# Graph message-passing layer with layer normalisation, edge MLP and GRU update

A Trainium2 kernel in raw Bass, and a series of changes to it. Each change is traced through the code, then its result is given.

The first phase runs 14 batches of 7 tiles of 128 nodes: the sync queue loads `x` into `xt`, Vector computes the statistics, and Vector, GpSimd and Scalar share the normalisation into `xn`. Tensor transposes each tile, Scalar keeps the ReLU in `hT`, and the products with `w1_src` go through `stage` to `p_rows` in DRAM. The fast path then runs 125 chunks of five groups of 640 edges: GpSimd gathers rows of `p_rows`, Vector builds one-hot operands in `onehot` and `lhs`, and Tensor forms the pre-activations and the sums of the messages. A GRU update finishes 100 nodes per chunk behind the edge work, and a flag selects a general path when the destination windows do not fit. Each engine has its own queue, and the kernel's own semaphore increments and waits order the queues and the dependent instructions within one.

## The inputs

The reference program's inputs, by name, type and shape:

~~~text
x: float32 [12500, 128]
src: int32 [400000]
dst: int32 [400000]
edge_attr_32: float32 [400000, 32]
L0_gnn_w1: float32 [288, 128]
L0_gnn_b1: float32 [128]
L0_gnn_w2: float32 [128, 128]
L0_gnn_b2: float32 [128]
L0_gnn_w_ih: float32 [128, 384]
L0_gnn_b_ih: float32 [384]
L0_gnn_w_hh: float32 [128, 384]
L0_gnn_b_hh: float32 [384]
~~~

## The kernel

This version passes the check below. Parts that the changes do not touch are left out, as marked.

~~~python
from contextlib import ExitStack
import concourse.bass as bass
from concourse import mybir
ALU = mybir.AluOpType
ACT = mybir.ActivationFunctionType
AX = mybir.AxisListType
F32 = mybir.dt.float32
I32 = mybir.dt.int32
P = 128
EPS = 1e-05
N = 12500
NT = -(-N // P)
NPAD = NT * P
NB = 7
LOADS_AHEAD = 4
POOL_FROM = 1
ACT_FROM = 5
BATCHES = NT // NB
TAIL = N - (NT - 1) * P
assert BATCHES % 2 == 0 and BATCHES * NB == NT
E = 400000
T = 5
G = 5
GE = T * P
GROUPS = E // GE
CHUNKS = GROUPS // G
EVEN = CHUNKS // 16 * 16
TILES = GROUPS * T
assert CHUNKS * G * GE == E
ED = 32
WB = P - ED
W = WB - 1
BMAX = N - W
FN = N // CHUNKS
assert FN * CHUNKS == N
LAG = 2
LN = LAG * FN
SETS = ((0, 1, 2), (3, 4))
NSETS = len(SETS)
SET_OF = {s: k for k, members in enumerate(SETS) for s in members}
STARTS = {members[0]: k for k, members in enumerate(SETS)}
ENDS = {members[-1]: k for k, members in enumerate(SETS)}
ONEHOT_PLACE = (0, 1, 2, 0, 1)
AHEAD = 3
PGAP = P + 4
PICKED = 3
PICKS_DVE = ((0, 8), (32, 8), (64, 8), (96, 8))
PICKS_ACT = ((8, 24), (40, 24), (72, 24), (104, 24))
TURN_PICKS = tuple((d[0], d[1] + a[1]) for d, a in zip(PICKS_DVE, PICKS_ACT))
assert sorted(e for first, n in PICKS_DVE + PICKS_ACT for e in range(first, first + n)) == list(range(P))
IN_RANGE = "src holds node indices, 0 to N - 1"
BASE_IN_RANGE = "the window's base is a least node index, and a minimum holds it at BMAX"
D = 128
GATES = 3 * D
ROW = D + 4
def gather_tiles(s):
    return T - 1 if s == PICKED else T
def gnn_kernel(nc, x, src_cols, dst_cols, dst_rows, src_tiles, dst_tiles, ea_t, w1, b1, w2, b2, w_ih, b_ih, w_hh, b_hh, out):
    p_rows = nc.dram_tensor("p_rows", [NPAD, D], F32, kind="Internal").ap()
    base_f_dram = nc.dram_tensor("base_f_dram", [CHUNKS, NSETS], F32, kind="Internal").ap()
    base_i_dram = nc.dram_tensor("base_i_dram", [CHUNKS, NSETS], I32, kind="Internal").ap()
    q_rows = nc.dram_tensor("q_rows", [NPAD, D], F32, kind="Internal").ap()
    sum_rows = nc.dram_tensor("sum_rows", [NPAD, ROW], F32, kind="Internal").ap()
    with ExitStack() as ctx:
        def sb(name, shape, dt=F32):
            return ctx.enter_context(nc.sbuf_tensor(name, shape, dt))
        def sem(name):
            return ctx.enter_context(nc.semaphore(name))
        def sems(name, n):
            return [sem(f"{name}{i}") for i in range(n)]
        acc = sb("acc", [P, NPAD])
        xt = acc[:, :].rearrange("p (n f) -> p n f", f=D)
        hT = sb("hT", [P, NPAD])
        low = sb("low", [P, NPAD])
        deg = low[0:1, :]
        SW = NB * D
        stage = [low[:, k * SW:(k + 1) * SW].rearrange("p (n f) -> p n f", f=D) for k in range(2)]
        at = 2 * SW
        dst_nat = low[0:CHUNKS, at:at + G * GE].bitcast(I32)
        at += G * GE
        w1_src = low[:, at:at + D]
        at += D
        w2_sb = low[:, at:at + D]
# ... lines 84 to 155 left out
        ps = ctx.enter_context(nc.psum_tensor("ps", [P, 4096], F32))
# ... lines 157 to 166 left out
        xT_ps = [ps[:, k * 1024:k * 1024 + NB * D] for k in range(2)]
        p_ps = [ps[:, 2048 + k * 1024:2048 + k * 1024 + NB * D] for k in range(2)]
        setup_ps = ps[:, 0:512]
        violT_ps = ps[0:1, 1536:1536 + CHUNKS]
        w1_in, weights_in, bias_in, dst_in, dstn_in = (sem(n) for n in ("w1_in", "weights_in", "bias_in", "dst_in", "dstn_in"))
        ident_zeroed, consts_ready, ranges_ready, viol_ready, violT_ready, flag_ready = (sem(n) for n in (
            "ident_zeroed", "consts_ready", "ranges_ready", "viol_ready", "violT_ready", "flag_ready"))
        base_stored, base_bc_in, base_i_in, eps_set, dve_chain = (sem(n) for n in ("base_stored", "base_bc_in", "base_i_in", "eps_set", "dve_chain"))
        w2T_ready, w2T_copied, w2ih_ready, w2ih_copied = (sem(n) for n in ("w2T_ready", "w2T_copied", "w2ih_ready", "w2ih_copied"))
        pad_zeroed, x_tail_in = sem("pad_zeroed"), sem("x_tail_in")
        x_in = sems("x_in", 2)
        stats_done, aggr_done, std_ready, rstd_done, shift_ready = (sems(n, 2) for n in (
            "stats_done", "aggr_done", "std_ready", "rstd_done", "shift_ready"))
        scaled, xn_dve_ready, xn_pool_ready, xn_act_ready, xT_ready, hT_kept = (sems(n, 2) for n in (
            "scaled", "xn_dve_ready", "xn_pool_ready", "xn_act_ready", "xT_ready", "hT_kept"))
        p_ready, p_copied, p_stored = (sems(n, 2) for n in ("p_ready", "p_copied", "p_stored"))
        dst_rel_ready, ones_set, acc_zeroed, deg_zeroed, iota_kept = (sem(n) for n in (
            "dst_rel_ready", "ones_set", "acc_zeroed", "deg_zeroed", "iota_kept"))
        idx_in, ea_in, dst_row_in, rows_in = (sems(n, G) for n in ("idx_in", "ea_in", "dst_row_in", "rows_in"))
        onehot_ready, lhs_ready, pre_ready = (sems(n, G) for n in ("onehot_ready", "lhs_ready", "pre_ready"))
# ... lines 187 to 202 left out
        def wait(eng, s, value):
            if not (isinstance(value, int) and value <= 0):
                eng.wait_ge(s, value)
        def before(c, s, back):
            c2, s2 = (c, s - back) if s >= back else (c - 1, s - back + G)
            return None if isinstance(c, int) and c2 < 0 else (c2, s2)
        def after(c, s, ahead):
            return (c, s + ahead) if s + ahead < G else (c + 1, s + ahead - G)
        def exists(group):
            return group is not None and not (isinstance(group[0], int) and group[0] >= CHUNKS)
        def onehot_holder(c, s):
            return before(c, s, next(b for b in range(1, G + 1) if ONEHOT_PLACE[(s - b) % G] == ONEHOT_PLACE[s]))
        def set_before(c, k):
            c2, k2 = (c, k - 1) if k else (c - 1, NSETS - 1)
            return None if isinstance(c, int) and c2 < 0 else (c2, k2)
        def over_chunks(eng, body, first=0):
            for c in range(first, LAG + 2):
                body(c)
            with eng.Fori(LAG + 2, CHUNKS - 1) as c:
                body(c)
            body(CHUNKS - 1)
        def finishing(c):
            known = isinstance(c, int)
            return (c - LAG if not known or LAG <= c < CHUNKS else None, c - LAG - 1 if not known or c > LAG else None)
        def over_fin(eng, body):
            body(0)
            with eng.Fori(1, CHUNKS) as n:
                body(n)
        def choose(eng, fast, general):
            eng.wait_ge(flag_ready, 1)
            misfit = eng.value_load(flag_i[0:1, 0:1], min_val=0, max_val=1)
            with eng.If(misfit == 0):
                fast()
            with eng.Else():
                general()
        @block.sync
        def _(sp):
            def load_x(k, par):
                xv = x[0:(NT - 1) * P, :].rearrange("(n p) f -> p n f", p=P)
                sp.dma_start(xt[:, bass.ds(k * NB, NB), :], xv[:, bass.ds(k * NB, NB), :]).then_inc(x_in[par], 16)
            pv = p_rows.rearrange("(n p) f -> p n f", p=P)
            def store(i, par):
                sp.wait_ge(p_copied[par], i + 1)
                sp.dma_start(pv[:, bass.ds((i * 2 + par) * NB, NB), :], stage[par]).then_inc(p_stored[par], 16)
            def load_next(i, par):
                sp.wait_ge(x_in[par], i * 16)
                load_x(i * 2 + par, par)
            load_x(0, 0)
            load_x(1, 1)
            sp.dma_start(w1_src, w1[0:D, :]).then_inc(w1_in, 16)
            for i in range(1, LOADS_AHEAD):
                for par in range(2):
                    load_next(i, par)
            def load_indices(c, s):
                wait(sp, rows_in[s], c * (16 * gather_tiles(s)))
                sp.dma_start(idx[:, s, :], src_cols[bass.ds(c * (G * P) + s * P, P), :]).then_inc(idx_in[s], 16)
            for s in range(G):
                load_indices(0, s)
            sp.wait_ge(pad_zeroed, 1)
            sp.dma_start(xt[0:TAIL, NT - 1, :], x[(NT - 1) * P:N, :]).then_inc(x_tail_in, 16)
            turns = BATCHES // 2 - LOADS_AHEAD
            with sp.Fori(0, turns - 1) as i:
                for par in range(2):
                    load_next(i + LOADS_AHEAD, par)
                    store(i, par)
            i = turns - 1
            load_next(i + LOADS_AHEAD, 0)
            store(i, 0)
            k = BATCHES - 1
            sp.wait_ge(x_in[1], k // 2 * 16)
            xv = x[0:(NT - 1) * P, :].rearrange("(n p) f -> p n f", p=P)
            sp.dma_start(xt[:, k * NB:NT - 1, :], xv[:, k * NB:NT - 1, :]).then_inc(x_in[1], 16)
            store(i, 1)
            store(turns + 0, 0)
            store(turns + 0, 1)
            store(turns + 1, 0)
            store(turns + 1, 1)
            store(turns + 2, 0)
            store(turns + 2, 1)
            store(turns + 3, 0)
            store(turns + 3, 1)
            for first, last in ((0, EVEN), (EVEN, CHUNKS)):
                sp.dma_start(dst_nat[first:last, :], dst_rows[first:last, :]).then_inc(dstn_in, 16)
            sp.dma_start(w1_dst[:], w1[D:2 * D, :]).then_inc(weights_in, 16)
            sp.dma_start(rhs[WB:P, :, :], w1[2 * D:2 * D + ED, :].unsqueeze(1).to_broadcast([ED, NSETS, D])).then_inc(weights_in, 16)
            sp.dma_start(rhs[W:WB, :, :], b1.unsqueeze(0).unsqueeze(0).to_broadcast([1, NSETS, D])).then_inc(weights_in, 16)
            sp.dma_start(w2_sb, w2).then_inc(weights_in, 16)
            sp.dma_start(wih_sb, w_ih).then_inc(weights_in, 16)
            sp.dma_start(w1_keep[:], w1[0:D, :]).then_inc(weights_in, 16)
            sp.dma_start(whh_sb[:], w_hh).then_inc(weights_in, 16)
            nodes_of = src_tiles.rearrange("(c k) p -> c k p", k=G * T)[:, PICKED * T + T - 1, :]
            def load_picks(c, s):
                wait(sp, picked_act, (c - 1) * len(TURN_PICKS) + s + 1)
                wait(sp, picked_dve, (c - 1) * len(TURN_PICKS) + s + 1)
                first, n = TURN_PICKS[s]
                sp.dma_start(picks[:, first:first + n], nodes_of[bass.ds(c, 1), first:first + n]).then_inc(pick_in[s], 16)
            def load_destinations(c):
                wait(sp, dst_rel_ready, c)
                sp.dma_start(dst_int[:], dst_cols[:, bass.ds(c * (G * T), G * T)]).then_inc(dst_in, 16)
            def load_group(c, s):
                wait(sp, lhs_ready[s], c)
                sp.dma_start(dst_row[:, s, :], dst_rows[bass.ds(c, 1), s * GE:(s + 1) * GE].to_broadcast([WB, GE])).then_inc(dst_row_in[s], 16)
                wait(sp, pre_ready[s], c)
                sp.dma_start(lhs[WB:P, s, :, 0:P],
                             ea_t[:, bass.ds(c * (G * GE) + s * GE, GE)].rearrange("f (t p) -> f t p", t=T)).then_inc(ea_in[s], 16)
            def chunk(c):
# ... lines 309 to 318 left out
            def fast():
# ... lines 320 to 325 left out
                for par in range(2):
                    sp.wait_ge(p_stored[par], BATCHES // 2 * 16)
                    sp.wait_ge(xT_ready[par], BATCHES // 2)
                sp.wait_ge(ranges_ready, 1)
                sp.wait_ge(w2ih_copied, 2)
                sp.dma_start(deg[0:1, 0:N], acc[0:1, 0:N]).then_inc(deg_zeroed, 16)
                over_chunks(sp, chunk)
            def general():
# ... lines 334 to 339 left out
                with sp.Fori(0, TILES) as t:
                    sp.wait_ge(g_scattered, t * 16 + 16)
                    sp.dma_start(g_src, src_tiles[bass.ds(t, 1), :].rearrange("o p -> p o")).then_inc(g_src_in, 16)
                    sp.dma_start(g_dst, dst_tiles[bass.ds(t, 1), :].rearrange("o p -> p o")).then_inc(g_dst_in, 16)
                    sp.dma_start(lhs[WB:P, 0, 0, 0:P], ea_t[:, bass.ds(t * P, P)]).then_inc(g_ea_in, 16)
                sp.wait_ge(g_scattered, TILES * 16 + 16)
                def load_sums(j):
                    wait(sp, g_sumsT_ready, j)
                    sp.dma_start(g_sum, sum_rows[bass.ds(j * P, P), :]).then_inc(g_sums_in, 16)
                load_sums(0)
                with sp.Fori(1, NT) as j:
                    load_sums(j)
            choose(sp, fast, general)
        @block.gpsimd
        def _(pool):
            nc.gpsimd.memset(ident[:], 0.0).then_inc(ident_zeroed, 1)
            nc.gpsimd.memset(xt[:, NT - 1, :], 0.0).then_inc(pad_zeroed, 1)
            nc.gpsimd.iota(iota_w[:], [[1, W]], base=0, channel_multiplier=0, allow_small_or_imprecise_dtypes=True)
            nc.gpsimd.iota(iota_p[:], [[1, 1]], base=0, channel_multiplier=1, allow_small_or_imprecise_dtypes=True)
            nc.gpsimd.iota(floor_c[:], [[1, 1]], base=-FN, channel_multiplier=FN, allow_small_or_imprecise_dtypes=True)
            pool.wait_ge(ident_zeroed, 1)
            nc.gpsimd.affine_select(out=ident[:], in_=ident[:], compare_op=ALU.not_equal, fill=1.0, base=0,
                                    pattern=[[-1, P]], channel_multiplier=1).then_inc(consts_ready, 1)
            def normalise(i, par, first):
                pool.wait_ge(shift_ready[par], i + 1)
                if not first:
                    pool.wait_ge(xT_ready[par], i)
                k = ACT_FROM - POOL_FROM
                xr = acc[:, bass.ds((i * 2 + par) * (NB * D) + POOL_FROM * D, k * D)].rearrange("p (n f) -> p n f", f=D)
                y = xn[par][:, POOL_FROM * D:ACT_FROM * D].rearrange("p (n f) -> p n f", f=D)
                scale, offset = (v[:, par, POOL_FROM:ACT_FROM].unsqueeze(2).to_broadcast([P, k, D]) for v in (rstd, shift))
                nc.gpsimd.tensor_tensor(y, xr, scale, ALU.mult).then_inc(scaled[par], 1)
                pool.wait_ge(scaled[par], i + 1)
                nc.gpsimd.tensor_tensor(y, y, offset, ALU.add).then_inc(xn_pool_ready[par], 1)
            for par in range(2):
                normalise(0, par, True)
# ... lines 376 to 378 left out
            for par in range(2):
                pool.wait_ge(p_stored[par], BATCHES // 2 * 16)
            arrived_reg = pool.alloc_register("indices_arrived")
            def chunk(c):
# ... lines 383 to 386 left out
                for s in range(G):
                    pool.wait_ge(p_stored[1], BATCHES // 2 * 16)
                    pool.wait_ge(idx_in[s], arrived)
                    wait(pool, seg_ready[s], c)
                    for t in range(gather_tiles(s)):
                        pool.indirect_dma_start(
# ... lines 393 to 395 left out
            def general():
                for s in range(G):
                    pool.wait_ge(rows_in[s], 16 * gather_tiles(s))
                nc.gpsimd.memset(g_zero, 0.0).then_inc(g_zeroed, 1)
                nc.gpsimd.memset(g_one, 1.0).then_inc(g_zeroed, 1)
                nc.gpsimd.memset(g_earlier, 1.0).then_inc(g_zeroed, 1)
                pool.wait_ge(g_zeroed, 3)
                nc.gpsimd.affine_select(out=g_earlier, in_=g_earlier, compare_op=ALU.is_gt, fill=0.0, base=0,
                                        pattern=[[-1, P]], channel_multiplier=1).then_inc(g_mask_set, 1)
                pool.wait_ge(g_q_stored, NT * 16)
                pool.dma_start(sum_rows.rearrange("(n p) f -> p n f", p=P),
                               g_zero.unsqueeze(1).to_broadcast([P, NT, ROW])).then_inc(g_scattered, 16)
                arrived = pool.alloc_register("tile_arrived")
                with pool.Fori(0, TILES) as t:
                    pool.reg_add(arrived, t * 16, 16)
                    pool.wait_ge(p_stored[1], BATCHES // 2 * 16)
                    pool.wait_ge(g_src_in, arrived)
                    pool.wait_ge(g_dst_in, arrived)
                    pool.wait_ge(g_scattered, arrived)
                    for gathered, (buffer, table, index) in zip(g_gathered, ((g_p, p_rows, g_src), (g_q, q_rows, g_dst), (g_sum, sum_rows, g_dst))):
                        pool.indirect_dma_start(out=buffer, out_offset=None, in_=table[:, :],
                                                in_offset=bass.IndirectOffsetOnAxis(ap=index, axis=0)).then_inc(gathered, 16)
                    pool.reg_add(arrived, t, 1)
                    pool.wait_ge(flag_ready, 1)
                    pool.wait_ge(g_new_ready, arrived)
                    pool.indirect_dma_start(out=sum_rows[:, :], out_offset=bass.IndirectOffsetOnAxis(ap=g_out_idx, axis=0),
                                            in_=g_new, in_offset=None, bounds_check=NPAD - 1,
# ... lines 423 to 425 left out
        def _(act):
# ... lines 427 to 431 left out
            def deviation(i, par):
                act.wait_ge(aggr_done[par], i + 1)
                nc.scalar.activation(std[:, par, :], mv[:, par, :, 1], ACT.Sqrt, bias=eps_col[:]).then_inc(std_ready[par], 1)
            def normalise(i, par, first):
                act.wait_ge(shift_ready[par], i + 1)
                if not first:
                    act.wait_ge(xT_ready[par], i)
                for t in range(ACT_FROM, NB):
                    last = nc.scalar.activation(xn[par][:, t * D:(t + 1) * D],
                                                acc[:, bass.ds((i * 2 + par) * (NB * D) + t * D, D)], ACT.Identity,
                                                bias=shift[:, par, t:t + 1], scale=rstd[:, par, t:t + 1])
                last.then_inc(xn_act_ready[par], 1)
            def relu_tiles(i, par):
                act.wait_ge(xT_ready[par], i + 1)
                nc.scalar.activation(hT[:, bass.ds((i * 2 + par) * (NB * D), NB * D)], xT_ps[par], ACT.Relu).then_inc(hT_kept[par], 1)
            def copy_products(i, par, first):
                act.wait_ge(p_ready[par], i + 1)
                if not first:
                    act.wait_ge(p_stored[par], i * 16)
                nc.scalar.copy(stage[par].rearrange("p n f -> p (n f)"), p_ps[par]).then_inc(p_copied[par], 1)
            def turn(i, first):
                deviation(i, 1)
                normalise(i, 0, False)
                relu_tiles(i - 1, 1)
# ... lines 456 to 493 left out
            for par in range(2):
                act.wait_ge(hT_kept[par], BATCHES // 2)
            def copy_window(c, k):
                b = nc.values_load(base_i[0:1, bass.ds(c * NSETS + k, 1)], (mybir.EngineType.Activation,), min_val=0, max_val=BMAX,
                                   skip_runtime_bounds_check_because=BASE_IN_RANGE)
                old = set_before(c, k)
                if old:
                    act.wait_ge(q_ready[old[1]], old[0] + 1)
                nc.scalar.copy(h_win[:], hT[:, bass.ds(b, W)]).then_inc(h_win_ready[k], 1)
            def copy_q(c, k):
                act.wait_ge(q_ready[k], c + 1)
                wait(act, pre_ready[SETS[k][-1]], c)
                nc.scalar.copy(rhs[0:W, k, :], q_ps).then_inc(rhs_ready[k], 1)
            def wait_picks(c, s):
                act.wait_ge(pick_in[s], c * 16 + 16)
                wait(act, pre_ready[PICKED], c)
            def load_picks(c, s):
                first, n = PICKS_ACT[s]
                _, nodes = nc.values_load_multi_w_load_instructions(
                    picks[0:1, first:first + n], (mybir.EngineType.Activation,),
                    min_val=0, max_val=N - 1, skip_runtime_bounds_check_because=IN_RANGE)
                return nodes
            def pick_columns(c, s, nodes):
                for e, node in enumerate(nodes, PICKS_ACT[s][0]):
                    last = nc.scalar.copy(picked[:, e:e + 1], hT[:, bass.ds(node, 1)])
                last.then_inc(picked_act, 1)
            def relu_message(c, s):
                act.wait_ge(summed[s], c + 1)
                m = rows[:, s, 0:gather_tiles(s), :]
                nc.scalar.activation(m, m, ACT.Relu).then_inc(message_ready[s], 1)
                if s == PICKED:
                    nc.scalar.activation(rows[:, s, T - 1, :], pre_ps[s % 2][:, (T - 1) * D:GE], ACT.Relu).then_inc(message_ready[s], 1)
            def load_x_fin(n):
                wait(act, out_ready, n)
                act.dma_start(x_fin[:], x[bass.ds(n * FN, FN), :]).then_inc(x_fin_in, 16)
            def gate_activations(n):
                act.wait_ge(gates_ready, n + 1)
                wait(act, upd_ready, n)
                for g in range(2):
                    last = nc.scalar.activation(rz[:, g, :], gate_ps[:, g, :], ACT.Sigmoid, bias=brz_col[:, g:g + 1])
                last.then_inc(rz_ready, 1)
            def candidate(n):
                act.wait_ge(n_pre_ready, n + 1)
                nc.scalar.activation(cand[:], cand[:], ACT.Tanh, bias=bih_col[:, 2:3]).then_inc(cand_ready, 1)
            def store(n):
                act.wait_ge(out_ready, n + 1)
                act.dma_start(out[bass.ds(n * FN, FN), :], out_fin[:]).then_inc(stored, 16)
# ... lines 541 to 563 left out
            def chunk(c):
                for s in range(G):
                    step(c, s)
            def fin(n):
                load_x_fin(n)
                gate_activations(n)
                candidate(n)
                store(n)
# ... lines 572 to 594 left out
            def general():
                for s in range(G):
                    act.wait_ge(rows_in[s], 16 * gather_tiles(s))
                def q_tile(j):
                    wait(act, g_q_ready, j)
                    nc.scalar.copy(g_bc, hT[:, bass.ds(j * P, P)]).then_inc(g_h_ready, 1)
                    wait(act, g_q_stored, j * 16)
                    act.wait_ge(g_q_ready, j + 1)
                    nc.scalar.copy(g_q, seg_ps[:, 0:D]).then_inc(g_q_copied, 1)
# ... lines 604 to 606 left out
                with act.Fori(0, TILES) as t:
                    act.wait_ge(g_summed, t + 1)
                    nc.scalar.activation(g_p, g_p, ACT.Relu).then_inc(g_message_ready, 1)
                with act.Fori(0, NT) as j:
                    act.wait_ge(g_sumsT_ready, j + 1)
# ... lines 612 to 615 left out
            choose(act, fast, general)
        @block.vector
        def _(dve):
            chain = [0]
            def link(ins):
                chain[0] += 1
                ins.then_inc(dve_chain, 1)
                dve.wait_ge(dve_chain, chain[0])
            nc.vector.memset(eps_col[:], EPS).then_inc(eps_set, 1)
            nc.vector.memset(lhs[2 * ED:WB, :, :, 0:P], 1.0).then_inc(ones_set, 1)
            turn_reg = dve.alloc_register("turn")
            def statistics(i, par, first):
                turn = 1
                if not first:
                    dve.reg_add(turn_reg, i, 1)
                    turn = turn_reg
                dve.wait_ge(x_in[par], i * 16 + 16)
                for t in range(NB):
                    last = nc.vector.bn_stats(stats[:, par, t, :], acc[:, bass.ds((i * 2 + par) * (NB * D) + t * D, D)])
                last.then_inc(stats_done[par], 1)
                dve.wait_ge(eps_set, 1)
                dve.wait_ge(stats_done[par], turn)
                for t in range(NB):
                    last = nc.vector.bn_aggr(mv[:, par, t, :], stats[:, par, t, :])
                last.then_inc(aggr_done[par], 1)
            def scales(i, par, first):
                if not first:
                    dve.wait_ge(xn_pool_ready[par], i)
                dve.wait_ge(std_ready[par], i + 1)
                nc.vector.reciprocal(rstd[:, par, :], std[:, par, :]).then_inc(rstd_done[par], 1)
                dve.wait_ge(rstd_done[par], i + 1)
                nc.vector.scalar_tensor_tensor(out=shift[:, par, :], in0=mv[:, par, :, 0], scalar=-1.0, in1=rstd[:, par, :],
                                               op0=ALU.mult, op1=ALU.mult).then_inc(shift_ready[par], 1)
            def normalise(i, par, first):
                if not first:
                    dve.wait_ge(xT_ready[par], i)
                for t in range(POOL_FROM):
                    last = nc.vector.tensor_scalar(xn[par][:, t * D:(t + 1) * D],
                                                   acc[:, bass.ds((i * 2 + par) * (NB * D) + t * D, D)],
                                                   mv[:, par, t, 0:1], rstd[:, par, t:t + 1], ALU.subtract, ALU.mult)
                last.then_inc(xn_dve_ready[par], 1)
# ... lines 657 to 663 left out
            scales(1, 0, False)
            with dve.Fori(1, BATCHES // 2 - 1) as i:
                statistics(i, 1, False)
                normalise(i, 0, False)
                scales(i, 1, False)
                statistics(i + 1, 0, False)
                normalise(i, 1, False)
                scales(i + 1, 0, False)
            i = BATCHES // 2 - 1
            dve.wait_ge(x_tail_in, 16)
            statistics(i, 1, False)
            normalise(i, 0, False)
            scales(i, 1, False)
            normalise(i, 1, False)
            for par in range(2):
                dve.wait_ge(xT_ready[par], BATCHES // 2)
            nc.vector.memset(acc[:, 0:N], 0.0).then_inc(acc_zeroed, 1)
            dve.wait_ge(bias_in, 48)
            nc.vector.tensor_tensor(brz_col[:], bih_col[:, 0:2], bhh_col[:, 0:2], ALU.add)
            dve.wait_ge(hT_kept[0], BATCHES // 2)
            dve.wait_ge(consts_ready, 1)
            nc.vector.tensor_copy(iota_ps, iota_w[:]).then_inc(iota_kept, 1)
# ... lines 686 to 697 left out
            dve.wait_ge(consts_ready, 1)
            link(nc.vector.tensor_tensor(viol[0:CHUNKS, 1:2], floor_c[0:CHUNKS, :], viol[0:CHUNKS, 1:2], ALU.subtract))
            nc.vector.tensor_tensor(viol[0:CHUNKS, 2:3], viol[0:CHUNKS, 0:1], viol[0:CHUNKS, 1:2], ALU.max).then_inc(viol_ready, 1)
            dve.wait_ge(violT_ready, 1)
            link(nc.vector.tensor_reduce(flag_f[:], violT_ps, AX.X, ALU.max))
            nc.vector.tensor_scalar(flag_i[:], flag_f[:], 0.0, None, ALU.is_gt).then_inc(flag_ready, 1)
            dve.wait_ge(base_bc_in, 16)
            dve.wait_ge(base_i_in, 16)
            nc.vector.tensor_scalar(node_at[:], base_bc[:], iota_p[:], None, ALU.add).then_inc(ones_set, 1)
            dve.wait_ge(ones_set, 2)
            dve.wait_ge(iota_kept, 1)
            def relative(c):
                dve.wait_ge(dst_in, c * 16 + 16)
                wait(dve, onehot_ready[G - 1], c)
                for k, members in enumerate(SETS):
                    tiles = slice(members[0] * T, (members[-1] + 1) * T)
                    last = nc.vector.tensor_scalar(dst_rel[:, tiles], dst_int[:, tiles], base_bc[:, bass.ds(c * NSETS + k, 1)], None,
                                                   ALU.subtract)
                last.then_inc(dst_rel_ready, 1)
            def build_onehot(c, s):
                user = onehot_holder(c, s)
                if user:
                    dve.wait_ge(seg_ready[user[1]], user[0] + 1)
                dve.wait_ge(dst_rel_ready, c + 1)
                nc.vector.tensor_tensor(onehot[:, ONEHOT_PLACE[s], :, 0:W],
                                        dst_rel[:, s * T:(s + 1) * T].unsqueeze(2).to_broadcast([P, T, W]),
                                        iota_ps.unsqueeze(1).to_broadcast([P, T, W]), ALU.is_equal).then_inc(onehot_ready[s], 1)
            def build_lhs(c, s):
                dve.wait_ge(dst_row_in[s], c * 16 + 16)
                wait(dve, pre_ready[s], c)
                wait(dve, counted[SET_OF[s]], c)
                nc.vector.tensor_scalar(lhs[0:W, s, :, 0:P], dst_row[0:W, s, :].rearrange("w (t p) -> w t p", t=T),
                                        node_at[0:W, bass.ds(c * NSETS + SET_OF[s], 1)], 0.0, ALU.is_equal, ALU.add,
                                        accum_out=count[0:W, s:s + 1]).then_inc(lhs_ready[s], 1)
            def sum_counts(c, k):
                members = SETS[k]
                for s in members:
                    dve.wait_ge(lhs_ready[s], c + 1)
                wait(dve, seg_ready[members[-1]], c)
                nc.vector.tensor_reduce(set_count[0:W, k:k + 1], count[0:W, members[0]:members[-1] + 1], AX.X, ALU.add).then_inc(counted[k], 1)
            def wait_picks(c, s):
                dve.wait_ge(pick_in[s], c * 16 + 16)
                wait(dve, pre_ready[PICKED], c)
            def load_picks(c, s):
                first, n = PICKS_DVE[s]
                _, nodes = nc.values_load_multi_w_load_instructions(
                    picks[0:1, first:first + n], (mybir.EngineType.DVE,),
                    min_val=0, max_val=N - 1, skip_runtime_bounds_check_because=IN_RANGE)
                return nodes
            def pick_columns(c, s, nodes):
                for e, node in enumerate(nodes, PICKS_DVE[s][0]):
                    last = nc.vector.tensor_copy(picked[:, e:e + 1], hT[:, bass.ds(node, 1)])
                last.then_inc(picked_dve, 1)
            def add_pre(c, s):
                k = gather_tiles(s)
                dve.wait_ge(pre_ready[s], c + 1)
                dve.wait_ge(rows_in[s], c * (16 * k) + 16 * k)
                r = rows[:, s, 0:k, :].rearrange("p t f -> p (t f)")
                nc.vector.tensor_tensor(r, r, pre_ps[s % 2][:, 0:k * D], ALU.add).then_inc(summed[s], 1)
# ... lines 757 to 767 left out
            def candidate_pre(n):
                dve.wait_ge(rz_ready, n + 1)
                nc.vector.scalar_tensor_tensor(out=upd[:], in0=gate_ps[:, 3, :], scalar=bhh_col[:, 2:3], in1=rz[:, 0, :],
                                               op0=ALU.add, op1=ALU.mult).then_inc(fin_chain, 1)
                dve.wait_ge(fin_chain, n * 3 + 1)
                nc.vector.tensor_tensor(cand[:], upd[:], gate_ps[:, 2, :], ALU.add).then_inc(n_pre_ready, 1)
# ... lines 774 to 781 left out
            def residual(n):
                dve.wait_ge(back_ready, n + 1)
                dve.wait_ge(x_fin_in, n * 16 + 16)
                wait(dve, stored, n * 16)
                nc.vector.tensor_tensor(out_fin[:], x_fin[:], back_ps, ALU.add).then_inc(out_ready, 1)
# ... lines 787 to 817 left out
            def chunk(c):
                for s in range(G):
                    step(c, s)
            def fin(n):
                candidate_pre(n)
                update(n)
                residual(n)
            def finish_last():
# ... lines 826 to 831 left out
                dve.wait_ge(cand_ready, n + 1)
                nc.vector.tensor_tensor(last_upd, hT[:, N - LN:N], last_cand, ALU.subtract).then_inc(fin_chain, 1)
                dve.wait_ge(rz_ready, n + 2)
                dve.wait_ge(fin_chain, n * 3 + 2)
# ... lines 836 to 855 left out
            def general():
                dve.wait_ge(g_mask_set, 1)
                dve.wait_ge(g_q_stored, NT * 16)
                nc.vector.memset(g_new, 0.0)
                with dve.Fori(0, TILES) as t:
                    step = [0]
                    steps = 8
                    def then(ins):
                        step[0] += 1
                        ins.then_inc(g_chain, 1)
                        dve.wait_ge(g_chain, t * steps + step[0])
# ... lines 867 to 889 left out
        def _(pe):
            pe.wait_ge(consts_ready, 1)
            pe.wait_ge(w1_in, 16)
            def transpose_rows(i, par, first):
                pe.wait_ge(xn_dve_ready[par], i + 1)
                pe.wait_ge(xn_pool_ready[par], i + 1)
                pe.wait_ge(xn_act_ready[par], i + 1)
                if not first:
                    pe.wait_ge(hT_kept[par], i)
                for t in range(NB):
                    last = nc.tensor.transpose(xT_ps[par][:, t * D:(t + 1) * D], xn[par][:, t * D:(t + 1) * D], ident[:])
                last.then_inc(xT_ready[par], 1)
            def products(i, par, first):
                pe.wait_ge(hT_kept[par], i + 1)
                if not first:
                    pe.wait_ge(p_copied[par], i)
                for t in range(NB):
                    last = nc.tensor.matmul(p_ps[par][:, t * D:(t + 1) * D], hT[:, (i * 2 + par) * (NB * D) + t * D:(i * 2 + par) * (NB * D) + (t + 1) * D], w1_src,
                                            start=True, stop=True)
                last.then_inc(p_ready[par], 1)
            transpose_rows(0, 0, True)
            transpose_rows(0, 1, True)
            products(0, 0, True)
            transpose_rows(1, 0, False)
            products(0, 1, True)
            for i in range(1, BATCHES // 2 - 1):
                transpose_rows(i, 1, False)
                products(i, 0, False)
# ... lines 918 to 923 left out
            for par in range(2):
                pe.wait_ge(hT_kept[par], BATCHES // 2)
                pe.wait_ge(p_copied[par], BATCHES // 2)
            pe.wait_ge(viol_ready, 1)
            nc.tensor.transpose(violT_ps, viol[0:CHUNKS, 2:3], ident[0:CHUNKS, 0:CHUNKS]).then_inc(violT_ready, 1)
            pe.wait_ge(weights_in, 16 * 7)
            nc.tensor.transpose(setup_ps[:, 0:D], w2_sb, ident[:]).then_inc(w2T_ready, 1)
            pe.wait_ge(w2T_copied, 1)
            nc.tensor.matmul(setup_ps[:, 0:GATES], w2T, wih_sb, start=True, stop=True).then_inc(w2ih_ready, 1)
            pe.wait_ge(w2ih_copied, 1)
            pe.wait_ge(bias_in, 48)
            nc.tensor.matmul(setup_ps[0:1, 0:GATES], b2_col[:], wih_sb, start=True, stop=True).then_inc(w2ih_ready, 1)
            pe.wait_ge(w2ih_copied, 2)
            def window_product(c, k):
                old = set_before(c, k)
                if old:
                    pe.wait_ge(rhs_ready[old[1]], old[0] + 1)
                pe.wait_ge(h_win_ready[k], c + 1)
                nc.tensor.matmul(q_ps, h_win[:], w1_dst[:], start=True, stop=True).then_inc(q_ready[k], 1)
            def pre_activation(c, s):
                old = before(c, s, {0: 1, 1: 3}.get(s, 2))
                if old and old[1] == PICKED:
                    pe.wait_ge(message_ready[PICKED], old[0] * 2 + 2)
                elif old:
                    pe.wait_ge(summed[old[1]], old[0] + 1)
# ... lines 949 to 961 left out
            def segment_sums(c, s):
                k = SET_OF[s]
                pe.wait_ge(onehot_ready[s], c + 1)
                pe.wait_ge(message_ready[s], c * 2 + 2 if s == PICKED else c + 1)
                old = set_before(c, k)
                if s in STARTS and old:
# ... lines 968 to 976 left out
            def gates(n):
# ... lines 978 to 980 left out
                for g in range(3):
# ... lines 982 to 984 left out
                    if g < 2:
                        nc.tensor.matmul(gate_ps[:, g, :], whh_sb[:, cols], h, start=False, stop=True)
                nc.tensor.matmul(gate_ps[:, 3, :], whh_sb[:, 2 * D:3 * D], h, start=True, stop=True).then_inc(gates_ready, 1)
            def back(n):
                pe.wait_ge(upd_ready, n + 1)
                nc.tensor.transpose(back_ps, upd[:], ident[:]).then_inc(back_ready, 1)
            def step(c, s):
                n, ending = finishing(c)
# ... lines 993 to 1007 left out
            def chunk(c):
                for s in range(G):
                    step(c, s)
            def fin(n):
                gates(n)
                back(n)
# ... lines 1014 to 1044 left out
            def general():
                pe.wait_ge(g_zeroed, 3)
                pe.wait_ge(g_b1_in, 16)
                def q_tile(j):
                    pe.wait_ge(g_h_ready, j + 1)
                    wait(pe, g_q_copied, j)
                    nc.tensor.matmul(seg_ps[:, 0:D], g_bc, w1_dst[:], start=True, stop=False)
                    nc.tensor.matmul(seg_ps[:, 0:D], g_one, g_b1, start=False, stop=True).then_inc(g_q_ready, 1)
                q_tile(0)
                with pe.Fori(1, NT) as j:
                    q_tile(j)
                with pe.Fori(0, TILES) as t:
                    pe.wait_ge(g_bc_ready, t + 1)
                    nc.tensor.transpose(g_dst_ps, g_bc, ident[:]).then_inc(g_bcT_ready, 1)
                    pe.wait_ge(g_ea_in, t * 16 + 16)
                    nc.tensor.matmul(pre_ps[0][:, 0:D], lhs[WB:P, 0, 0, 0:P], rhs[WB:P, 0, :], start=True,
                                     stop=True).then_inc(g_pre_ready, 1)
                    pe.wait_ge(g_message_ready, t + 1)
                    nc.tensor.matmul(seg_ps[:, 0:D], g_eq, g_p, start=True, stop=True).then_inc(g_seg_ready, 1)
                def transpose_sums(j):
                    pe.wait_ge(g_sums_in, j * 16 + 16)
                    wait(pe, g_sumsT_kept, j)
                    nc.tensor.transpose(seg_ps[:, 0:P], g_sum[:, 0:D], ident[:])
                    nc.tensor.transpose(gate_ps1, g_sum[:, D:D + 1], ident[:]).then_inc(g_sumsT_ready, 1)
                transpose_sums(0)
                with pe.Fori(1, NT) as j:
                    transpose_sums(j)
                pe.wait_ge(g_sumsT_kept, NT)
                over_fin(pe, fin)
            choose(pe, fast, general)
_OUTS = [((N, D), "float32")]
def kernel(**inputs):
    import numpy as _np
    import concourse.bacc as _bacc
    from concourse import mybir as _mybir
    from concourse.bass_utils import run_bass_kernel_spmd as _run
    src = _np.asarray(inputs["src"])
    dst = _np.asarray(inputs["dst"])
    w = {k: _np.ascontiguousarray(inputs["L0_gnn_" + k]) for k in ("w1", "b1", "w2", "b2", "w_ih", "b_ih", "w_hh", "b_hh")}
    for k in ("b_ih", "b_hh"):
        w[k] = _np.ascontiguousarray(w[k].reshape(3, D).T)
    laid = {
        "x": _np.ascontiguousarray(inputs["x"]),
        "src_cols": _np.ascontiguousarray(src.reshape(GROUPS, T, P).transpose(0, 2, 1).reshape(GROUPS * P, T)),
        "dst_cols": _np.ascontiguousarray(dst.reshape(GROUPS * T, P).T),
        "dst_rows": _np.ascontiguousarray(dst.reshape(CHUNKS, G * GE)),
        "src_tiles": _np.ascontiguousarray(src.reshape(TILES, P)),
        "dst_tiles": _np.ascontiguousarray(dst.reshape(TILES, P)),
        "ea_t": _np.ascontiguousarray(_np.asarray(inputs["edge_attr_32"]).T),
        **w,
    }
    nc = _bacc.Bacc("TRN2", target_bir_lowering=False, num_devices=1)
    arrays, args = {}, []
    for name, a in laid.items():
        arrays[f"in_{name}_dram"] = a
        args.append(nc.dram_tensor(f"in_{name}_dram", a.shape, _mybir.dt.from_np(a.dtype), kind="ExternalInput").ap())
    for i, (shape, dtype) in enumerate(_OUTS):
        dt = _mybir.dt.from_np(_np.dtype(dtype))
        args.append(nc.dram_tensor(f"out_{i}_dram", shape, dt, kind="ExternalOutput").ap())
# ... lines 1104 to 1107 left out
~~~

## The check

Each version is built for the chip and then run in the instruction-level simulator with its race detector on. The run must end, and the outputs must be finite and agree with the reference within bounds. A version can fail by a data race (a PSUM bank conflict among them), a semaphore race, a deadlock, NaN or inf, wrong values, a read of memory that it has not written, or a refusal by the build. The simulator fills memory that was never written with NaN and refuses most reads of bytes that still belong to an earlier tile.

## Change 1, to the kernel above

~~~diff
--- before.py
+++ after.py
@@ -357,7 +357,8 @@
             nc.gpsimd.iota(iota_w[:], [[1, W]], base=0, channel_multiplier=0, allow_small_or_imprecise_dtypes=True)
             nc.gpsimd.iota(iota_p[:], [[1, 1]], base=0, channel_multiplier=1, allow_small_or_imprecise_dtypes=True)
             nc.gpsimd.iota(floor_c[:], [[1, 1]], base=-FN, channel_multiplier=FN, allow_small_or_imprecise_dtypes=True)
-            pool.wait_ge(ident_zeroed, 1)
+            nc.gpsimd.memset(lhs[2 * ED:WB, :, :, 0:P], 1.0).then_inc(ident_zeroed, 1)
+            pool.wait_ge(ident_zeroed, 2)
             nc.gpsimd.affine_select(out=ident[:], in_=ident[:], compare_op=ALU.not_equal, fill=1.0, base=0,
                                     pattern=[[-1, P]], channel_multiplier=1).then_inc(consts_ready, 1)
             def normalise(i, par, first):
@@ -622,7 +623,6 @@
                 ins.then_inc(dve_chain, 1)
                 dve.wait_ge(dve_chain, chain[0])
             nc.vector.memset(eps_col[:], EPS).then_inc(eps_set, 1)
-            nc.vector.memset(lhs[2 * ED:WB, :, :, 0:P], 1.0).then_inc(ones_set, 1)
             turn_reg = dve.alloc_register("turn")
             def statistics(i, par, first):
                 turn = 1
@@ -704,7 +704,7 @@
             dve.wait_ge(base_bc_in, 16)
             dve.wait_ge(base_i_in, 16)
             nc.vector.tensor_scalar(node_at[:], base_bc[:], iota_p[:], None, ALU.add).then_inc(ones_set, 1)
-            dve.wait_ge(ones_set, 2)
+            dve.wait_ge(ones_set, 1)
             dve.wait_ge(iota_kept, 1)
             def relative(c):
                 dve.wait_ge(dst_in, c * 16 + 16)
~~~

The change moves the memset of `lhs[2 * ED:WB, :, :, 0:P]` from Vector to GpSimd, counts it on `ident_zeroed`, which is now awaited at 2, and lowers the Vector wait on `ones_set` to 1. Two things are to be checked: whether the wait on `consts_ready` orders `build_lhs` after the moved memset, and whether `ones_set` at 1 is reached only once `node_at` is written.

`ident_zeroed` gets one increment from the `ident` memset and one from the moved memset. `pool.wait_ge(ident_zeroed, 2)` takes both before `affine_select` issues and raises `consts_ready`. Vector passes `dve.wait_ge(consts_ready, 1)` ahead of every `build_lhs`, so the ones in partitions 64 to 95 land before rows 0 to 94 are overwritten. The printed increment left on `ones_set` is that of the `tensor_scalar` into `node_at`, so 1 means `node_at` is written. Both places hold.

On the Pool queue the memset comes straight after the iota into `floor_c`, and the queue's first wait stands one line below the memset. That iota starts at partition 0 and reaches past partition 79, so core 4 writes 64 to 79. The memset starts at `2 * ED` = 64, and, with the cores counted from an instruction's first partition, core 0 serves its first sixteen partitions. By the Trainium skill's GPSIMD Engine Reference, consecutive Pool instructions are no barrier between cores. Core 0 can finish its part of `floor_c` and enter the memset while core 4 is still writing. Two cores then write the same sixteen partitions at once, a data race.

Verdict: it fails with a data race.

Result: the version failed with a data race.

~~~text
RaceCondition: Serialization hazard (Pool instruction with Q7 core 4 writing SBUF partitions 64-79 then Pool instruction with Q7 core 0 writing SBUF partitions 64-79): the earlier instruction is Pool instruction #10 and engine Pool is only synchronized with Pool instructions through #4 when the current instruction issues; two Q7 cores both reading, or both writing, the same 16 SBUF partitions at the same time can corrupt data and hang the Pool engine (seen on trn2 hardware). Make the Pool engine wait for the earlier instruction's completion before it issues the current one.
Earlier instruction:
I-597 :  PL Iota out=[dt.float32@floor_c_set:[[1, 128], [1, 1]]] pattern=[[1, 1]] base=-100 channel_multiplier=100 
Current instruction:
[cut]
~~~

## Change 2, to the kernel above

~~~diff
--- before.py
+++ after.py
@@ -295,7 +295,7 @@
                 wait(sp, picked_act, (c - 1) * len(TURN_PICKS) + s + 1)
                 wait(sp, picked_dve, (c - 1) * len(TURN_PICKS) + s + 1)
                 first, n = TURN_PICKS[s]
-                sp.dma_start(picks[:, first:first + n], nodes_of[bass.ds(c, 1), first:first + n]).then_inc(pick_in[s], 16)
+                sp.dma_start(picks[:, first:first + n], src_tiles[bass.ds(c * (G * T) + PICKED * T + T - 1, 1), first:first + n]).then_inc(pick_in[s], 16)
             def load_destinations(c):
                 wait(sp, dst_rel_ready, c)
                 sp.dma_start(dst_int[:], dst_cols[:, bass.ds(c * (G * T), G * T)]).then_inc(dst_in, 16)
~~~

The change makes the sync queue's `load_picks` read its node indices straight from a row of `src_tiles` instead of through the rearranged view `nodes_of`. Two things are to be checked: whether row `c * (G * T) + PICKED * T + T - 1` is the row that `nodes_of` gave for every `c`, and whether the new slice has the shape that `picks[:, first:first + n]` needs.

`src_tiles` is laid out by `src.reshape(TILES, P)`, 3125 rows of 128. `nodes_of` splits those rows as `(c k)` with k = `G * T` = 25 and keeps k = `PICKED * T + T - 1` = 19, so its row `c` is row 25c + 19. The new index is `c * (G * T)` plus 19, the same row. At the last chunk, c = 124, it is 3119, inside 3125. `load_indices` and `load_destinations` already pass products of `c` to `bass.ds`, so a loop value serves as well as an integer.

`TURN_PICKS` is (0, 32), (32, 32), (64, 32), (96, 32). `bass.ds(..., 1)` keeps a row dimension of 1, and `first:first + n` takes 32 columns, so the source is [1, 32], the shape that the slice of `nodes_of` had. The readers take `picks[0:1, first:first + n]`. `src_tiles` is an input that this DMA only reads. The waits at `(c - 1) * len(TURN_PICKS) + s + 1` still hold each refill until both engines have finished turn `s` of the chunk before.

Verdict: it passes the check.

Result: the version passed the check.

## Change 3, to the kernel above

~~~diff
--- before.py
+++ after.py
@@ -16,7 +16,6 @@
 POOL_FROM = 1
 ACT_FROM = 5
 BATCHES = NT // NB
-TAIL = N - (NT - 1) * P
 assert BATCHES % 2 == 0 and BATCHES * NB == NT
 E = 400000
 T = 5
@@ -71,6 +70,7 @@
         acc = sb("acc", [P, NPAD])
         xt = acc[:, :].rearrange("p (n f) -> p n f", f=D)
         hT = sb("hT", [P, NPAD])
+        hT_nodes = hT[:, :].rearrange("f (p n) -> f n p", n=NT)
         low = sb("low", [P, NPAD])
         deg = low[0:1, :]
         SW = NB * D
@@ -173,7 +173,6 @@
             "ident_zeroed", "consts_ready", "ranges_ready", "viol_ready", "violT_ready", "flag_ready"))
         base_stored, base_bc_in, base_i_in, eps_set, dve_chain = (sem(n) for n in ("base_stored", "base_bc_in", "base_i_in", "eps_set", "dve_chain"))
         w2T_ready, w2T_copied, w2ih_ready, w2ih_copied = (sem(n) for n in ("w2T_ready", "w2T_copied", "w2ih_ready", "w2ih_copied"))
-        pad_zeroed, x_tail_in = sem("pad_zeroed"), sem("x_tail_in")
         x_in = sems("x_in", 2)
         stats_done, aggr_done, std_ready, rstd_done, shift_ready = (sems(n, 2) for n in (
             "stats_done", "aggr_done", "std_ready", "rstd_done", "shift_ready"))
@@ -238,9 +237,9 @@
         @block.sync
         def _(sp):
             def load_x(k, par):
-                xv = x[0:(NT - 1) * P, :].rearrange("(n p) f -> p n f", p=P)
+                xv = x.rearrange("(p n) f -> p n f", p=P)
                 sp.dma_start(xt[:, bass.ds(k * NB, NB), :], xv[:, bass.ds(k * NB, NB), :]).then_inc(x_in[par], 16)
-            pv = p_rows.rearrange("(n p) f -> p n f", p=P)
+            pv = p_rows.rearrange("(p n) f -> p n f", p=P)
             def store(i, par):
                 sp.wait_ge(p_copied[par], i + 1)
                 sp.dma_start(pv[:, bass.ds((i * 2 + par) * NB, NB), :], stage[par]).then_inc(p_stored[par], 16)
@@ -258,8 +257,6 @@
                 sp.dma_start(idx[:, s, :], src_cols[bass.ds(c * (G * P) + s * P, P), :]).then_inc(idx_in[s], 16)
             for s in range(G):
                 load_indices(0, s)
-            sp.wait_ge(pad_zeroed, 1)
-            sp.dma_start(xt[0:TAIL, NT - 1, :], x[(NT - 1) * P:N, :]).then_inc(x_tail_in, 16)
             turns = BATCHES // 2 - LOADS_AHEAD
             with sp.Fori(0, turns - 1) as i:
                 for par in range(2):
@@ -268,10 +265,7 @@
             i = turns - 1
             load_next(i + LOADS_AHEAD, 0)
             store(i, 0)
-            k = BATCHES - 1
-            sp.wait_ge(x_in[1], k // 2 * 16)
-            xv = x[0:(NT - 1) * P, :].rearrange("(n p) f -> p n f", p=P)
-            sp.dma_start(xt[:, k * NB:NT - 1, :], xv[:, k * NB:NT - 1, :]).then_inc(x_in[1], 16)
+            load_next(i + LOADS_AHEAD, 1)
             store(i, 1)
             store(turns + 0, 0)
             store(turns + 0, 1)
@@ -353,7 +347,6 @@
         @block.gpsimd
         def _(pool):
             nc.gpsimd.memset(ident[:], 0.0).then_inc(ident_zeroed, 1)
-            nc.gpsimd.memset(xt[:, NT - 1, :], 0.0).then_inc(pad_zeroed, 1)
             nc.gpsimd.iota(iota_w[:], [[1, W]], base=0, channel_multiplier=0, allow_small_or_imprecise_dtypes=True)
             nc.gpsimd.iota(iota_p[:], [[1, 1]], base=0, channel_multiplier=1, allow_small_or_imprecise_dtypes=True)
             nc.gpsimd.iota(floor_c[:], [[1, 1]], base=-FN, channel_multiplier=FN, allow_small_or_imprecise_dtypes=True)
@@ -443,7 +436,7 @@
                 last.then_inc(xn_act_ready[par], 1)
             def relu_tiles(i, par):
                 act.wait_ge(xT_ready[par], i + 1)
-                nc.scalar.activation(hT[:, bass.ds((i * 2 + par) * (NB * D), NB * D)], xT_ps[par], ACT.Relu).then_inc(hT_kept[par], 1)
+                nc.scalar.activation(hT_nodes[:, bass.ds((i * 2 + par) * NB, NB), :], xT_ps[par].rearrange("f (n p) -> f n p", p=P), ACT.Relu).then_inc(hT_kept[par], 1)
             def copy_products(i, par, first):
                 act.wait_ge(p_ready[par], i + 1)
                 if not first:
@@ -670,7 +663,6 @@
                 normalise(i, 1, False)
                 scales(i + 1, 0, False)
             i = BATCHES // 2 - 1
-            dve.wait_ge(x_tail_in, 16)
             statistics(i, 1, False)
             normalise(i, 0, False)
             scales(i, 1, False)
@@ -904,7 +896,7 @@
                 if not first:
                     pe.wait_ge(p_copied[par], i)
                 for t in range(NB):
-                    last = nc.tensor.matmul(p_ps[par][:, t * D:(t + 1) * D], hT[:, (i * 2 + par) * (NB * D) + t * D:(i * 2 + par) * (NB * D) + (t + 1) * D], w1_src,
+                    last = nc.tensor.matmul(p_ps[par][:, t * D:(t + 1) * D], hT_nodes[:, (i * 2 + par) * NB + t, :], w1_src,
                                             start=True, stop=True)
                 last.then_inc(p_ready[par], 1)
             transpose_rows(0, 0, True)
@@ -1084,7 +1076,7 @@
     for k in ("b_ih", "b_hh"):
         w[k] = _np.ascontiguousarray(w[k].reshape(3, D).T)
     laid = {
-        "x": _np.ascontiguousarray(inputs["x"]),
+        "x": _np.concatenate([_np.asarray(inputs["x"]), _np.zeros((NPAD - N, D), _np.float32)]),
         "src_cols": _np.ascontiguousarray(src.reshape(GROUPS, T, P).transpose(0, 2, 1).reshape(GROUPS * P, T)),
         "dst_cols": _np.ascontiguousarray(dst.reshape(GROUPS * T, P).T),
         "dst_rows": _np.ascontiguousarray(dst.reshape(CHUNKS, G * GE)),
~~~

The change pads `x` to `NPAD` rows, gives each partition `NT` consecutive nodes, reaches `hT` through the strided view `hT_nodes`, and drops the separate tail load with its semaphores. Two things are to be checked: whether `hT` columns and `p_rows` rows still stand in node order for every later reader, and whether the `x_in` waits alone cover all of `xt` that `statistics` reads.

With NT = 98, partition p of `xt` holds nodes 98p to 98p + 97. Transposing tile n puts node 98p + n in column p, and `hT_nodes` writes it to column 98p + n of `hT`. `products` reads that view, and `pv` sends output partition p to row 98p + n of `p_rows`. Node order is kept. A window of `hT` now spans several batches, but Scalar waits for both `hT_kept` at 7 before `copy_window`. Tensor waits for both before it raises `violT_ready`, which Vector awaits. Pool awaits both `p_stored` at 112 before gathering.

Each parity issues loads 0 to 6: one at the start, three ahead, two in `sp.Fori(0, turns - 1)`, one after it. Each fills seven tiles on all 128 partitions, so 14 loads fill all 98 tiles, and the host supplies zeros for rows 12500 to 12543. `load_next` waits for `i * 16`, so one load per semaphore is in flight. `statistics` waits for `i * 16 + 16`, 112 on the last turn, so every tile that it reads has landed.

Verdict: it passes the check.

Result: the version passed the check.
